# Filler matmuls that keep TensorE active during its waits, with their zero operand, semaphore and PSUM targets

A Trainium2 kernel in raw Bass, reviewed for correctness before it was run.

## The reference

~~~python
import numpy as np
import jax
import jax.numpy as jnp
def _softmax(x, axis=-1):
    return jax.nn.softmax(x, axis=axis)
def _gelu(x):
    return jax.nn.gelu(x, approximate=True)
def _silu(x):
    return jax.nn.silu(x)
def _sigmoid(x):
    return jax.nn.sigmoid(x)
def _layernorm(x, axis=-1, eps=1e-5):
    m = jnp.mean(x, axis=axis, keepdims=True)
    v = jnp.var(x, axis=axis, keepdims=True)
    return (x - m) / jnp.sqrt(v + eps)
def _scatter_add(tgt, idx, src, axis=0):
    return tgt.at[idx].add(src)
def _segment_sum(src, seg, n):
    return jax.ops.segment_sum(src, seg, n)
kernel_name = 'mk_conv_seq_d1_conv_nchw1024_6e6e71'
def setup_inputs(seed: int = 0):
    np.random.seed(seed)
    _w = jnp.asarray
    def _rec_inputs():
        import jax
        import jax.numpy as jnp
        _gk = jax.random.key(seed)
        x = -0.000125 + 0.9999 * jax.random.normal(jax.random.fold_in(_gk, 1), (32, 1024, 32, 32), jnp.float32)
        return x
    x = _rec_inputs()
    def _L0_conv_setup():
        import jax, jax.numpy as jnp
        import numpy as np
        HPLANES = 256
        def _maxpool2(x):
            B, C, H, W = x.shape
            return x.reshape(B, C, H // 2, 2, W // 2, 2).max(axis=(3, 5))
        key = jax.random.key(seed)
        ks = jax.random.split(key, 5)
        B, C, H, W = (32, 1024, 32, 32)
        hp = HPLANES
        std = 0.01
        return {'x': jax.random.normal(ks[0], (B, C, H, W), jnp.float32), 'theta_w': jax.random.normal(ks[1], (hp, C), jnp.float32) * std, 'theta_b': jnp.zeros((hp,), jnp.float32), 'phi_w': jax.random.normal(ks[2], (hp, C), jnp.float32) * std, 'phi_b': jnp.zeros((hp,), jnp.float32), 'g_w': jax.random.normal(ks[3], (hp, C), jnp.float32) * std, 'g_b': jnp.zeros((hp,), jnp.float32), 'z_w': jax.random.normal(ks[4], (C, hp), jnp.float32) * std, 'z_b': jnp.zeros((C,), jnp.float32)}
    _L0_conv_all = _L0_conv_setup()
    _L0_conv_in = {k: v for k, v in _L0_conv_all.items() if k in ('theta_w', 'theta_b', 'phi_w', 'phi_b', 'g_w', 'g_b', 'z_w', 'z_b', )}
    del _L0_conv_all
    return {
        "x": x,
        "L0_conv_theta_w": _L0_conv_in["theta_w"],
        "L0_conv_theta_b": _L0_conv_in["theta_b"],
        "L0_conv_phi_w": _L0_conv_in["phi_w"],
        "L0_conv_phi_b": _L0_conv_in["phi_b"],
        "L0_conv_g_w": _L0_conv_in["g_w"],
        "L0_conv_g_b": _L0_conv_in["g_b"],
        "L0_conv_z_w": _L0_conv_in["z_w"],
        "L0_conv_z_b": _L0_conv_in["z_b"],
    }
def reference(x, L0_conv_theta_w, L0_conv_theta_b, L0_conv_phi_w, L0_conv_phi_b, L0_conv_g_w, L0_conv_g_b, L0_conv_z_w, L0_conv_z_b):
    import jax
    import jax.numpy as jnp
    def _L0_conv_ref(x, theta_w, theta_b, phi_w, phi_b, g_w, g_b, z_w, z_b):
        import jax, jax.numpy as jnp
        import numpy as np
        HPLANES = 256
        def _maxpool2(x):
            B, C, H, W = x.shape
            return x.reshape(B, C, H // 2, 2, W // 2, 2).max(axis=(3, 5))
        B, C, H, W = x.shape
        hp = theta_w.shape[0]
        q = jnp.einsum('bchw,dc->bdhw', x, theta_w) + theta_b[None, :, None, None]
        q = q.reshape(B, hp, H * W)
        xpool = _maxpool2(x)
        k = jnp.einsum('bchw,dc->bdhw', xpool, phi_w) + phi_b[None, :, None, None]
        k = k.reshape(B, hp, -1)
        v = jnp.einsum('bchw,dc->bdhw', xpool, g_w) + g_b[None, :, None, None]
        v = v.reshape(B, hp, -1)
        qk = jnp.einsum('bdn,bdm->bnm', q, k) * hp ** (-0.5)
        p = jax.nn.softmax(qk, axis=-1)
        vp = jnp.einsum('bdm,bnm->bdn', v, p)
        vp = vp.reshape(B, hp, H, W)
        out = jnp.einsum('bdhw,cd->bchw', vp, z_w) + z_b[None, :, None, None]
        return out + x
    def _gn(v, G=32, eps=1e-5):
        B_, C_, H_, W_ = v.shape
        g = v.reshape(B_, G, C_ // G, H_, W_)
        m = jnp.mean(g, axis=(2, 3, 4), keepdims=True)
        s = jnp.var(g, axis=(2, 3, 4), keepdims=True)
        return ((g - m) / jnp.sqrt(s + eps)).reshape(v.shape)
    def _ln_c(v, eps=1e-6):
        m = jnp.mean(v, axis=1, keepdims=True)
        s = jnp.var(v, axis=1, keepdims=True)
        return (v - m) / jnp.sqrt(s + eps)
    def _ln_t(v, eps=1e-5):
        m = jnp.mean(v, axis=-1, keepdims=True)
        s = jnp.var(v, axis=-1, keepdims=True)
        return (v - m) / jnp.sqrt(s + eps)
    def _to_tokens(v):
        B_, C_, H_, W_ = v.shape
        return v.reshape(B_, C_, H_ * W_).transpose(0, 2, 1)
    def _from_tokens(t, like):
        B_, C_, H_, W_ = like.shape
        return t.transpose(0, 2, 1).reshape(B_, C_, H_, W_)
    x = _L0_conv_ref(x, L0_conv_theta_w, L0_conv_theta_b, L0_conv_phi_w, L0_conv_phi_b, L0_conv_g_w, L0_conv_g_b, L0_conv_z_w, L0_conv_z_b)
    return x
_drawn_inputs = setup_inputs
def setup_inputs(seed=0):
    import zlib
    import numpy as np
    out = dict(_drawn_inputs(seed))
    spreads = {'L0_conv_theta_b': (0.0, 0.8),
     'L0_conv_phi_b': (0.0, 0.8),
     'L0_conv_g_b': (0.0, 0.467),
     'L0_conv_z_b': (0.0, 0.1)}
    factors = {'L0_conv_theta_w': 8.0, 'L0_conv_phi_w': 8.0}
    for name, (base, spread) in spreads.items():
        noise = np.random.default_rng([zlib.crc32(name.encode()), seed]).standard_normal(out[name].shape)
        drawn = base * np.exp(spread * noise) if base else spread * noise
        out[name] = jnp.asarray(drawn.astype(out[name].dtype))
    for name, factor in factors.items():
        out[name] = (out[name] * factor).astype(out[name].dtype)
    return out
~~~

## The kernel before

This version passed the check below.

~~~python
import concourse.bass as bass
from concourse import mybir
from contextlib import ExitStack
P = 128
Q = 32
IMAGES = 32
C = 1024
D = 256
SIDE = 32
N = SIDE * SIDE
M = N // 4
KT = C // P
DT = D // P
MT = M // P
H = N // 2
MH = M // 2
NT = H // P
HALVES = 2 * IMAGES
PERIOD = 2
FIRST = 2
TAIL = 4
TURNS = (HALVES - FIRST - TAIL) // PERIOD
CH = 4
KC = KT // CH
XB = 4
XS = 4
SCALE = float(D) ** -0.5
PIECES = 4
WP = KT * D // PIECES
THETA, PHI, G = range(3)
TH_B, PH_B, G_B, Z_B = 0, DT, 2 * DT, 3 * DT
NB = 3 * DT + KT
HI, LO = 0, 1
PRODUCTS = ((HI, HI), (HI, LO), (LO, HI))
HB = H // 2
TB = KT // 2
A11, A12, S4, A22N, S1, S2, S3 = range(7)
B11, B21, T3, B22, T1, T2, T4 = range(7)
B12 = T3
SPLITS = ((B11, T3), (T1, T4 + 1), (T3, T1))
P1, P2, P6, P5, P7, P3, P4 = range(7)
A_TOP, U_TOP, C11, V_BOT, C22, C12, C21 = range(7)
SUMS = 14
def non_local_block(nc, x, theta_wt, phi_wt, g_wt, z_wt, biases, out):
    f32 = mybir.dt.float32
    f32r = mybir.dt.float32r
    ALU = mybir.AluOpType
    ACT = mybir.ActivationFunctionType
    AX = mybir.AxisListType
    x_v = x.rearrange("b (k p) (j n) -> b j p k n", p=P, j=2)
    out_v = out.rearrange("b (k p) (j n) -> b j p k n", p=P, j=2)
    weights_dram = [w.rearrange("(c k p) d -> c p k d", c=PIECES, p=P) for w in (theta_wt, phi_wt, g_wt)]
    z_dram = z_wt.rearrange("(t p) (c n) -> c t p n", p=P, n=WP)
    with ExitStack() as ctx:
        def sb(name, shape, dt):
            return ctx.enter_context(nc.sbuf_tensor(name, shape, dt))
        def sem(name):
            return ctx.enter_context(nc.semaphore(name))
        theta = [sb(f"theta_{s}", [P, KT, D], f32r) for s in ("hi", "lo")]
        phi = [sb(f"phi_{s}", [P, KT, D], f32r) for s in ("hi", "lo")]
        gw = [sb(f"g_{s}", [P, KT, D], f32r) for s in ("hi", "lo")]
        weights = [theta, phi, gw]
        zw = [sb(f"z_{s}", [P, 7, TB * P], f32r) for s in ("hi", "lo")]
        bias = sb("bias", [P, NB], f32)
        phi_bias = sb("phi_bias", [P, DT], f32)
        xb = [sb(f"x{i}", [P, KC, H], f32) for i in range(XB)]
        xs = [[sb(f"x_split_{s}{i}", [P, KC, H], f32r) for s in ("hi", "lo")] for i in range(XS)]
        x_top = [sb(f"x_top{i}", [P, TB, H], f32) for i in range(2)]
        x_bot = sb("x_bot", [P, TB, H], f32)
        pooled = sb("pooled", [P, KT, MH], f32)
        xp = [sb(f"xp_{s}", [P, KT, M], f32r) for s in ("hi", "lo")]
        q = [sb(f"q_{s}", [P, DT, H], f32r) for s in ("hi", "lo")]
        k = [sb(f"k_{s}", [P, DT, M], f32r) for s in ("hi", "lo")]
        vt = [sb(f"vt_{s}", [P, MT, D], f32r) for s in ("hi", "lo")]
        probs = sb("probs", [P, NT, M], f32)
        negmax = sb("negmax", [P, NT], f32)
        rowsum = sb("rowsum", [P, NT], f32)
        rowinv = sb("rowinv", [P, NT], f32)
        pt_raw = sb("pt_raw", [P, MT, H], f32)
        pt = [sb(f"pt_{s}", [P, MT, H], f32r) for s in ("hi", "lo")]
        att_f = sb("att_f", [P, 8, HB], f32)
        att = [sb(f"att_{s}", [P, 7, HB], f32r) for s in ("hi", "lo")]
        bank = [ctx.enter_context(nc.psum_tensor(f"bank{i}", [P, 512], f32)) for i in range(8)]
        q_bank = bank[0:2]
        s_bank = bank[2:4]
        a_bank = bank[4:6]
        k_bank, v_bank = bank[2], bank[6]
        o_y, o_v, o_x = bank[2:4], bank[4:6], bank[6:8]
        w_loaded = [[sem(f"w_loaded{i}{p}") for p in range(PIECES)] for i in range(len(weights))]
        z_loaded = [sem(f"z_loaded{p}") for p in range(PIECES)]
        bias_loaded = sem("bias_loaded")
        x_loaded = [sem(f"x_loaded{i}") for i in range(XB)]
        top_loaded = [[sem(f"top_loaded{i}{j}") for j in range(2)] for i in range(2)]
        bot_loaded = [sem(f"bot_loaded{j}") for j in range(2)]
        top_stored = [sem(f"top_stored{i}") for i in range(2)]
        bot_stored = [sem(f"bot_stored{j}") for j in range(2)]
        top_ready = sem("top_ready")
        bot_ready = sem("bot_ready")
        w_hi = sem("w_hi")
        w_ready = sem("w_ready")
        z_sum = sem("z_sum")
        z_hi = sem("z_hi")
        z_ready = sem("z_ready")
        phi_bias_ready = sem("phi_bias_ready")
        x_hi = sem("x_hi")
        x_ready = sem("x_ready")
        x_used = sem("x_used")
        pooled_done = sem("pooled_done")
        xp_hi = sem("xp_hi")
        xp_ready = sem("xp_ready")
        q_done = sem("q_done")
        q_hi = sem("q_hi")
        q_ready = sem("q_ready")
        k_done = sem("k_done")
        k_hi = sem("k_hi")
        k_ready = sem("k_ready")
        v_done = sem("v_done")
        v_hi = sem("v_hi")
        v_ready = sem("v_ready")
        s_done = sem("s_done")
        max_ready = sem("max_ready")
        exp_done = sem("exp_done")
        inv_done = sem("inv_done")
        p_ready = sem("p_ready")
        pt_raw_done = sem("pt_raw_done")
        pt_hi = sem("pt_hi")
        pt_ready = sem("pt_ready")
        a_done = sem("a_done")
        att_copied = sem("att_copied")
        t_done = sem("t_done")
        att_hi = sem("att_hi")
        att_ready = sem("att_ready")
        o_done = sem("o_done")
        o_added = sem("o_added")
        def raw(t):
            return t.bitcast(f32)
        def flat(t):
            return t[:, :, :].rearrange("p a b -> p (a b)")
        def piece(i, p, part):
            return flat(weights[i][part])[:, p * WP:(p + 1) * WP]
        def staged(i, p):
            if i == PHI:
                return flat((probs, att_f)[p // 2])[:, p % 2 * WP:(p % 2 + 1) * WP]
            return (x_top[0] if i == THETA else x_top[1])[:, p, :]
        def z_sums(i):
            return flat(att_f)[:, i * WP:(i + 1) * WP]
        def steps(eng, step):
            step(0, 0)
            step(0, 1)
            with eng.Fori(0, TURNS) as turn:
                for s in range(FIRST, FIRST + PERIOD):
                    step(turn, s)
            for s in range(FIRST, FIRST + TAIL):
                step(TURNS, s)
        def exists(turn, s, ahead):
            return not isinstance(turn, int) or PERIOD * turn + s + ahead < HALVES
        def begun(turn, s, least):
            return not isinstance(turn, int) or PERIOD * turn + s >= least
        def upto(turn, s, each, more):
            return turn * (PERIOD * each) + (s * each + more)
        def image_of(turn, s, more=0):
            return turn * (PERIOD // 2) + (s // 2 + more)
        def chunk_loads(turn, s, c):
            return turn * (PERIOD * CH // XB * 16) + 16 * ((CH * s + c) // XB + 1)
        def q_banks(turn, s):
            return a_bank if isinstance(turn, int) and PERIOD * turn + s == 1 else q_bank
        def x_chunk(s, c):
            return xb[(CH * s + c) % XB]
        def x_split(s, c):
            return xs[(CH * s + c) % XS]
        block = ctx.enter_context(nc.Block())
        @block.sync
        def _(sp):
            def load_x(turn, s, c):
                if begun(turn, s, 1):
                    if isinstance(turn, int):
                        sp.wait_ge(pooled_done, upto(turn, s, CH, c + 1 - XB))
                    sp.wait_ge(x_ready, upto(turn, s, CH, c + 1 - XB))
                sp.dma_start(x_chunk(s, c)[:, :, :], x_v[image_of(turn, s), s % 2, :, c * KC:(c + 1) * KC, :]).then_inc(
                    x_loaded[(CH * s + c) % XB], 16)
            def load_weights(i, p):
                sp.dma_start(staged(i, p).rearrange("p (k d) -> p k d", d=D), weights_dram[i][p]).then_inc(w_loaded[i][p], 16)
            def load_top(turn, s):
                if begun(turn, s, 2):
                    sp.wait_ge(top_stored[s % 2], turn * (PERIOD // 2 * 32) + 32 * (s // 2))
                else:
                    sp.wait_ge(w_ready, ((THETA, G)[s] + 1) * PIECES)
                for j in (1, 0):
                    sp.dma_start(x_top[s % 2][:, 2 * j:2 * j + 2, :], x_v[image_of(turn, s), s % 2, :, 2 * j:2 * j + 2, :]).then_inc(
                        top_loaded[s % 2][j], 16)
            def load_bot(turn, s):
                for j in range(2):
                    if begun(turn, s, 1):
                        sp.wait_ge(bot_stored[j], upto(turn, s, 16, 0))
                    else:
                        sp.wait_ge(z_ready, 7)
                    sp.dma_start(x_bot[:, 2 * j:2 * j + 2, :], x_v[image_of(turn, s), s % 2, :, TB + 2 * j:TB + 2 * j + 2, :]).then_inc(
                        bot_loaded[j], 16)
            def store_top(turn, s):
                for j in range(2):
                    sp.wait_ge(o_added, upto(turn, s, SUMS, 2 * C12 + j + 1))
                    sp.dma_start(out_v[image_of(turn, s), s % 2, :, 2 * j:2 * j + 2, :], x_top[s % 2][:, 2 * j:2 * j + 2, :]).then_inc(
                        top_stored[s % 2], 16)
            def store_bot(turn, s):
                for j in range(2):
                    sp.wait_ge(o_added, upto(turn, s, SUMS, 2 * C21 + j + 1))
                    sp.dma_start(out_v[image_of(turn, s), s % 2, :, TB + 2 * j:TB + 2 * j + 2, :], x_bot[:, 2 * j:2 * j + 2, :]).then_inc(
                        bot_stored[j], 16)
            for c in range(CH):
                load_weights(THETA, c)
                load_x(0, 0, c)
            for p in range(PIECES):
                load_weights(PHI, p)
            load_x(0, 1, 0)
            load_x(0, 1, 1)
            for p in range(PIECES):
                load_weights(G, p)
            load_x(0, 1, 2)
            load_x(0, 1, 3)
            for p in range(PIECES):
                sp.dma_start(x_bot[:, p, :], z_dram[p // 2, p % 2]).then_inc(z_loaded[p], 16)
            for c in range(CH):
                load_x(0, 2, c)
            def step(turn, s):
                load_top(turn, s)
                if begun(turn, s, 1):
                    load_bot(turn, s - 1)
                if exists(turn, s, 3):
                    for c in range(CH - 1):
                        load_x(turn, s + 3, c)
                if begun(turn, s, 1):
                    store_top(turn, s - 1)
                if exists(turn, s, 3):
                    load_x(turn, s + 3, CH - 1)
                if begun(turn, s, 1):
                    store_bot(turn, s - 1)
            steps(sp, step)
            last = FIRST + TAIL - 1
            load_bot(TURNS, last)
            store_top(TURNS, last)
            store_bot(TURNS, last)
            for j in range(2):
                sp.wait_ge(top_stored[j], IMAGES * 32)
                sp.wait_ge(bot_stored[j], HALVES * 16)
        @block.scalar
        def _(act):
            act.dma_start(bias[:, :], biases).then_inc(bias_loaded, 16)
            def hi_weights(i, p):
                act.wait_ge(w_loaded[i][p], 16)
                nc.scalar.activation(piece(i, p, HI), staged(i, p), ACT.Copy,
                                     scale=SCALE if i == PHI else 1.0).then_inc(w_hi, 1)
            def hi_x(turn, s, c):
                act.wait_ge(x_loaded[(CH * s + c) % XB], chunk_loads(turn, s, c))
                if begun(turn, s, 1) or c >= XS:
                    act.wait_ge(x_used, upto(turn, s, CH, c + 1 - XS))
                nc.scalar.activation(flat(x_split(s, c)[HI]), flat(x_chunk(s, c)), ACT.Copy).then_inc(x_hi, 1)
            def hi_pooled(turn, s, source):
                act.wait_ge(pooled_done, upto(turn, s, CH, CH))
                nc.scalar.activation(xp[HI][:, :, (s % 2) * MH:(s % 2 + 1) * MH], source, ACT.Copy).then_inc(xp_hi, 1)
            def hi_q(turn, s):
                for m in range(DT):
                    if m < DT - 1:
                        act.wait_ge(q_done, upto(turn, s, DT - 1, m + 1))
                    else:
                        act.wait_ge(x_used, upto(turn, s, CH, CH))
                    nc.scalar.activation(q[HI][:, m, :], q_banks(turn, s)[m][:, :], ACT.Identity,
                                         bias=bias[:, TH_B + m:TH_B + m + 1]).then_inc(q_hi, 1)
            def hi_k(image):
                act.wait_ge(k_done, image + 1)
                for m in range(DT):
                    nc.scalar.activation(k[HI][:, m, :], k_bank[:, m * M:(m + 1) * M], ACT.Identity,
                                         bias=phi_bias[:, m:m + 1]).then_inc(k_hi, 1)
            def hi_v(image):
                act.wait_ge(v_done, image + 1)
                nc.scalar.activation(flat(vt[HI]), v_bank[:, :], ACT.Copy).then_inc(v_hi, 1)
            def copy_att(turn, s):
                for m in range(DT):
                    act.wait_ge(a_done, upto(turn, s, DT, m + 1))
                    nc.scalar.activation(att_f[:, m:m + 3:2, :], a_bank[m][:, :].rearrange("p (j n) -> p j n", n=HB), ACT.Identity,
                                         bias=bias[:, G_B + m:G_B + m + 1]).then_inc(att_copied, 1)
            def hi_att(turn, s, group):
                if group:
                    act.wait_ge(t_done, upto(turn, s, 4, 2 + group))
                else:
                    act.wait_ge(att_copied, upto(turn, s, DT, DT))
                a, b = SPLITS[group]
                nc.scalar.activation(att[HI][:, a:b, :], att_f[:, a:b, :], ACT.Copy).then_inc(att_hi, 1)
            def add_bias(tile, i):
                return nc.scalar.activation(tile, tile, ACT.Identity, bias=bias[:, Z_B + i:Z_B + i + 1])
            def bias_top(turn, s):
                for j in range(2):
                    act.wait_ge(top_loaded[s % 2][j], turn * (PERIOD // 2 * 16) + 16 * (s // 2 + 1))
                    for i in (2 * j, 2 * j + 1):
                        last = add_bias(x_top[s % 2][:, i, :], i)
                    last.then_inc(top_ready, 1)
            def bias_bot(turn, s):
                for j in range(2):
                    act.wait_ge(bot_loaded[j], upto(turn, s, 16, 16))
                    for i in (2 * j, 2 * j + 1):
                        last = add_bias(x_bot[:, i, :], TB + i)
                    last.then_inc(bot_ready, 1)
            def hi_z(i, source, scale=1.0):
                nc.scalar.activation(zw[HI][:, i, :], source, ACT.Copy, scale=scale).then_inc(z_hi, 1)
            for c in range(CH):
                hi_weights(THETA, c)
                hi_x(0, 0, c)
            for p in range(PIECES):
                hi_weights(PHI, p)
            hi_x(0, 1, 0)
            hi_pooled(0, 0, pooled[:, :, :])
            hi_x(0, 1, 1)
            act.wait_ge(bias_loaded, 16)
            hi_q(0, 0)
            hi_x(0, 1, 2)
            hi_pooled(0, 1, pt_raw[:, :, :].rearrange("p a (b n) -> p (a b) n", n=MH))
            hi_x(0, 1, 3)
            for p in range(PIECES):
                hi_weights(G, p)
            for i, p in ((A11, 0), (A12, 1), (A22N, 3)):
                act.wait_ge(z_loaded[p], 16)
                hi_z(i, x_bot[:, p, :], -1.0 if i == A22N else 1.0)
            hi_x(0, 2, 0)
            for n, i in enumerate((S1, S3, S2, S4)):
                act.wait_ge(z_sum, n + 1)
                hi_z(i, z_sums(n))
            act.wait_ge(phi_bias_ready, 1)
            hi_k(0)
            hi_x(0, 2, 1)
            def exps(turn, s):
                for i in range(NT):
                    if i % 2 == 0:
                        act.wait_ge(max_ready, upto(turn, s, 2, i // 2 + 1))
                    nc.scalar.activation(probs[:, i, :], s_bank[i // 2][:, (i % 2) * M:(i % 2 + 1) * M], ACT.Exp,
                                         bias=negmax[:, i:i + 1], accum_out=rowsum[:, i:i + 1]).then_inc(exp_done, 1)
            def normalize(turn, s):
                act.wait_ge(inv_done, upto(turn, s, 1, 1))
                for i in range(NT):
                    nc.scalar.activation(probs[:, i, :], probs[:, i, :], ACT.Copy, scale=rowinv[:, i:i + 1]).then_inc(p_ready, 1)
            def hi_pt(turn, s):
                act.wait_ge(pt_raw_done, upto(turn, s, P // Q, P // Q))
                nc.scalar.activation(flat(pt[HI]), flat(pt_raw), ACT.Copy).then_inc(pt_hi, 1)
            def step_first(turn, s):
                exps(turn, s)
                normalize(turn, s)
                hi_v(image_of(turn, s))
                hi_x(turn, s + 2, 2)
                hi_q(turn, s + 1)
                bias_top(turn, s)
                hi_pt(turn, s)
                hi_x(turn, s + 2, 3)
                act.wait_ge(z_ready, 7)
                copy_att(turn, s)
                hi_att(turn, s, 0)
                hi_pooled(turn, s + 2, pooled[:, :, :])
            def step_even(turn, s):
                more, next_x = exists(turn, s, 1), exists(turn, s, 2)
                exps(turn, s)
                normalize(turn, s)
                hi_v(image_of(turn, s))
                hi_att(turn, s - 1, 1)
                hi_att(turn, s - 1, 2)
                if next_x:
                    hi_x(turn, s + 2, 0)
                bias_bot(turn, s - 1)
                if next_x:
                    hi_x(turn, s + 2, 1)
                bias_top(turn, s)
                hi_pt(turn, s)
                if next_x:
                    hi_x(turn, s + 2, 2)
                if more:
                    hi_q(turn, s + 1)
                if next_x:
                    hi_x(turn, s + 2, 3)
                    hi_pooled(turn, s + 2, pooled[:, :, :])
                copy_att(turn, s)
                hi_att(turn, s, 0)
            def step_odd(turn, s):
                more, next_x = exists(turn, s, 1), exists(turn, s, 2)
                exps(turn, s)
                hi_att(turn, s - 1, 1)
                normalize(turn, s)
                hi_att(turn, s - 1, 2)
                if next_x:
                    hi_x(turn, s + 2, 0)
                if next_x:
                    hi_x(turn, s + 2, 1)
                bias_bot(turn, s - 1)
                if next_x:
                    hi_pooled(turn, s + 2, pooled[:, :, :])
                    hi_x(turn, s + 2, 2)
                bias_top(turn, s)
                if more:
                    hi_q(turn, s + 1)
                if next_x:
                    hi_x(turn, s + 2, 3)
                hi_pt(turn, s)
                if more:
                    hi_k(image_of(turn, s, 1))
                copy_att(turn, s)
                hi_att(turn, s, 0)
            def step(turn, s):
                if not begun(turn, s, 1):
                    step_first(turn, s)
                else:
                    (step_even, step_odd)[s % 2](turn, s)
            steps(act, step)
            last = FIRST + TAIL - 1
            hi_att(TURNS, last, 1)
            hi_att(TURNS, last, 2)
            bias_bot(TURNS, last)
        @block.gpsimd
        def _(pool):
            def lo_x(turn, s, c):
                pool.wait_ge(x_hi, upto(turn, s, CH, c + 1))
                if begun(turn, s, 3):
                    pool.wait_ge(pooled_done, upto(turn, s, CH, c + 1))
                hi, lo = x_split(s, c)
                nc.gpsimd.tensor_tensor(flat(lo), flat(x_chunk(s, c)), raw(flat(hi)), ALU.subtract).then_inc(x_ready, 1)
            def lo_pooled(turn, s):
                ms = slice((s % 2) * MH, (s % 2 + 1) * MH)
                pool.wait_ge(xp_hi, upto(turn, s, 1, 1))
                nc.gpsimd.tensor_tensor(xp[LO][:, :, ms], pooled[:, :, :], raw(xp[HI][:, :, ms]),
                                        ALU.subtract).then_inc(xp_ready, 1)
            def lo_pt(turn, s):
                pool.wait_ge(pt_hi, upto(turn, s, 1, 1))
                nc.gpsimd.tensor_tensor(flat(pt[LO]), flat(pt_raw), raw(flat(pt[HI])), ALU.subtract).then_inc(pt_ready, 1)
            def difference(t, a, b):
                nc.gpsimd.tensor_tensor(att_f[:, t, :], att_f[:, a, :], att_f[:, b, :], ALU.subtract).then_inc(t_done, 1)
            def lo_att(turn, s, group):
                a, b = SPLITS[group]
                pool.wait_ge(att_hi, upto(turn, s, 3, group + 1))
                nc.gpsimd.tensor_tensor(att[LO][:, a:b, :], att_f[:, a:b, :], raw(att[HI][:, a:b, :]),
                                        ALU.subtract).then_inc(att_ready, 1)
            def blocks(turn, s):
                pool.wait_ge(att_copied, upto(turn, s, DT, DT))
                difference(T1, B12, B11)
                pool.wait_ge(t_done, upto(turn, s, 4, 1))
                difference(T2, B22, T1)
                lo_att(turn, s, 0)
                pool.wait_ge(t_done, upto(turn, s, 4, 2))
                difference(T4, T2, B21)
                difference(T3, B22, B12)
            for c in range(CH):
                lo_x(0, 0, c)
            lo_pooled(0, 0)
            pool.wait_ge(x_ready, CH + 2)
            lo_x(0, 1, 2)
            lo_x(0, 1, 3)
            lo_x(0, 2, 0)
            lo_x(0, 2, 1)
            def step_first(turn, s):
                lo_x(turn, s + 2, 2)
                lo_pt(turn, s)
                lo_x(turn, s + 2, 3)
                blocks(turn, s)
                lo_pooled(turn, s + 2)
            def step(turn, s):
                if not begun(turn, s, 1):
                    return step_first(turn, s)
                next_x = exists(turn, s, 2)
                lo_att(turn, s - 1, 1)
                lo_att(turn, s - 1, 2)
                if next_x:
                    lo_x(turn, s + 2, 0)
                    lo_x(turn, s + 2, 1)
                    if s % 2:
                        lo_pooled(turn, s + 2)
                        lo_x(turn, s + 2, 2)
                        lo_x(turn, s + 2, 3)
                lo_pt(turn, s)
                if next_x and s % 2 == 0:
                    lo_x(turn, s + 2, 2)
                    lo_x(turn, s + 2, 3)
                    lo_pooled(turn, s + 2)
                blocks(turn, s)
            steps(pool, step)
            last = FIRST + TAIL - 1
            lo_att(TURNS, last, 1)
            lo_att(TURNS, last, 2)
        @block.vector
        def _(dve):
            def lo_weights(i, p):
                dve.wait_ge(w_hi, i * PIECES + p + 1)
                nc.vector.scalar_tensor_tensor(out=piece(i, p, LO), in0=staged(i, p),
                                               scalar=SCALE if i == PHI else 1.0, in1=raw(piece(i, p, HI)),
                                               op0=ALU.mult, op1=ALU.subtract).then_inc(w_ready, 1)
            def max_pool(turn, s, c, target):
                dve.wait_ge(x_loaded[(CH * s + c) % XB], chunk_loads(turn, s, c))
                squares = x_chunk(s, c)[:, :, :].rearrange("p k (r two w tow) -> p (k r) w two tow", two=2, tow=2, w=SIDE // 2)
                nc.vector.tensor_reduce(flat(target)[:, c * KC * MH:(c + 1) * KC * MH].rearrange("p (r w) -> p r w", w=SIDE // 2),
                                        squares, AX.XY, ALU.max).then_inc(pooled_done, 1)
            def lo_q(turn, s):
                for m in range(DT):
                    dve.wait_ge(q_hi, upto(turn, s, DT, m + 1))
                    nc.vector.scalar_tensor_tensor(out=q[LO][:, m, :], in0=q_banks(turn, s)[m][:, :],
                                                   scalar=bias[:, TH_B + m:TH_B + m + 1], in1=raw(q[HI][:, m, :]),
                                                   op0=ALU.add, op1=ALU.subtract).then_inc(q_ready, 1)
            def lo_k(image):
                dve.wait_ge(k_hi, image * DT + DT)
                for m in range(DT):
                    nc.vector.scalar_tensor_tensor(out=k[LO][:, m, :], in0=k_bank[:, m * M:(m + 1) * M],
                                                   scalar=phi_bias[:, m:m + 1], in1=raw(k[HI][:, m, :]),
                                                   op0=ALU.add, op1=ALU.subtract).then_inc(k_ready, 1)
            def lo_v(image):
                dve.wait_ge(v_hi, image + 1)
                nc.vector.tensor_tensor(flat(vt[LO]), v_bank[:, :], raw(flat(vt[HI])), ALU.subtract).then_inc(v_ready, 1)
            def transpose_probs(turn, s, b):
                if b == 0:
                    dve.wait_ge(p_ready, upto(turn, s, NT, NT))
                for a in range(P // Q):
                    src = probs[a * Q:(a + 1) * Q, :, :].rearrange("p i (t b m) -> p i t b m", t=MT, m=Q)[:, :, :, b, :]
                    dst = pt_raw[b * Q:(b + 1) * Q, :, :].rearrange("p t (i a n) -> p i t a n", i=NT, n=Q)[:, :, :, a, :]
                    last = nc.vector.transpose(dst, src)
                last.then_inc(pt_raw_done, 1)
            def add(turn, s, which):
                group, source, rows, cols = ((P1, o_x, 0, 0), (P6, o_x, 0, 1), (P2, o_y, 0, 0), (P5, o_v, 1, 1),
                                             (P7, o_x, 1, 1), (P3, o_v, 0, 1), (P4, o_x, 1, 0))[which]
                for j in range(2):
                    dve.wait_ge(o_done, upto(turn, s, SUMS, 2 * group + j + 1))
                    if which == A_TOP:
                        dve.wait_ge(top_ready, upto(turn, s, 2, j + 1))
                    elif which == C11:
                        dve.wait_ge(o_added, upto(turn, s, SUMS, 2 * A_TOP + j + 1))
                    elif which == V_BOT:
                        dve.wait_ge(bot_ready, upto(turn, s, 2, j + 1))
                    elif which == C22:
                        dve.wait_ge(o_added, upto(turn, s, SUMS, 2 * V_BOT + j + 1))
                    tiles = (x_bot if rows else x_top[s % 2])[:, 2 * j:2 * j + 2, cols * HB:(cols + 1) * HB]
                    nc.vector.tensor_tensor(tiles, source[j][:, :].rearrange("p (i n) -> p i n", n=HB), tiles,
                                            ALU.add).then_inc(o_added, 1)
            def sum_z():
                def z_block(p):
                    return x_bot[:, p, :]
                dve.wait_ge(w_ready, (PHI + 1) * PIECES)
                for p in range(PIECES):
                    dve.wait_ge(z_loaded[p], 16)
                nc.vector.tensor_tensor(z_sums(0), z_block(2), z_block(3), ALU.add).then_inc(z_sum, 1)
                nc.vector.tensor_tensor(z_sums(1), z_block(0), z_block(2), ALU.subtract).then_inc(z_sum, 1)
                dve.wait_ge(z_sum, 1)
                nc.vector.tensor_tensor(z_sums(2), z_sums(0), z_block(0), ALU.subtract).then_inc(z_sum, 1)
                dve.wait_ge(z_sum, 3)
                nc.vector.tensor_tensor(z_sums(3), z_block(1), z_sums(2), ALU.subtract).then_inc(z_sum, 1)
            def lo_z(order):
                sources = ((A11, x_bot[:, 0, :], 0), (A12, x_bot[:, 1, :], 1), (S2, z_sums(2), 5), (S1, z_sums(0), 3),
                           (S3, z_sums(1), 4), (S4, z_sums(3), 6), (A22N, x_bot[:, 3, :], 2))
                for n in order:
                    i, source, at = sources[n]
                    dve.wait_ge(z_hi, at + 1)
                    nc.vector.scalar_tensor_tensor(out=zw[LO][:, i, :], in0=source, scalar=-1.0 if i == A22N else 1.0,
                                                   in1=raw(zw[HI][:, i, :]), op0=ALU.mult, op1=ALU.subtract).then_inc(z_ready, 1)
            def lo_x(c):
                dve.wait_ge(x_hi, CH + c + 1)
                dve.wait_ge(x_ready, CH + c)
                hi, lo = x_split(1, c)
                nc.vector.tensor_tensor(flat(lo), flat(x_chunk(1, c)), raw(flat(hi)), ALU.subtract).then_inc(x_ready, 1)
            for c in range(CH):
                lo_weights(THETA, c)
                max_pool(0, 0, c, pooled)
            max_pool(0, 1, 0, pt_raw)
            max_pool(0, 1, 1, pt_raw)
            lo_x(0)
            for p in range(PIECES):
                lo_weights(PHI, p)
            lo_x(1)
            max_pool(0, 1, 2, pt_raw)
            max_pool(0, 1, 3, pt_raw)
            dve.wait_ge(xp_hi, 2)
            nc.vector.tensor_tensor(xp[LO][:, :, MH:], pt_raw[:, :, :].rearrange("p a (b n) -> p (a b) n", n=MH),
                                    raw(xp[HI][:, :, MH:]), ALU.subtract).then_inc(xp_ready, 1)
            dve.wait_ge(bias_loaded, 16)
            nc.vector.tensor_scalar(phi_bias[:, :], bias[:, PH_B:PH_B + DT], SCALE, None,
                                    ALU.mult).then_inc(phi_bias_ready, 1)
            lo_q(0, 0)
            sum_z()
            dve.wait_ge(phi_bias_ready, 1)
            lo_k(0)
            for p in range(PIECES):
                lo_weights(G, p)
            def max_scores(turn, s):
                for b in range(2):
                    dve.wait_ge(s_done, upto(turn, s, 2, b + 1))
                    nc.vector.tensor_reduce(negmax[:, 2 * b:2 * b + 2], s_bank[b][:, :].rearrange("p (i m) -> p i m", m=M),
                                            AX.X, ALU.max, negate=True).then_inc(max_ready, 1)
            def invert(turn, s):
                dve.wait_ge(exp_done, upto(turn, s, NT, NT))
                nc.vector.reciprocal(rowinv[:, :], rowsum[:, :]).then_inc(inv_done, 1)
            def pool_ahead(turn, s, c):
                if exists(turn, s, 2):
                    if c == 0:
                        dve.wait_ge(xp_ready, upto(turn, s, 1, 2))
                    max_pool(turn, s + 2, c, pooled)
            def step_first(turn, s):
                max_scores(turn, s)
                lo_z((0, 1, 2))
                invert(turn, s)
                lo_z((3, 4))
                transpose_probs(turn, s, 0)
                transpose_probs(turn, s, 1)
                lo_v(image_of(turn, s))
                lo_q(turn, s + 1)
                transpose_probs(turn, s, 2)
                transpose_probs(turn, s, 3)
                lo_z((5, 6))
                for c in range(CH):
                    pool_ahead(turn, s, c)
            def step_even(turn, s):
                max_scores(turn, s)
                pool_ahead(turn, s, 0)
                invert(turn, s)
                pool_ahead(turn, s, 1)
                lo_v(image_of(turn, s))
                transpose_probs(turn, s, 0)
                transpose_probs(turn, s, 1)
                add(turn, s - 1, A_TOP)
                transpose_probs(turn, s, 2)
                transpose_probs(turn, s, 3)
                add(turn, s - 1, U_TOP)
                add(turn, s - 1, C11)
                pool_ahead(turn, s, 2)
                add(turn, s - 1, V_BOT)
                add(turn, s - 1, C22)
                pool_ahead(turn, s, 3)
                add(turn, s - 1, C12)
                lo_q(turn, s + 1)
                add(turn, s - 1, C21)
            def step_odd(turn, s):
                max_scores(turn, s)
                pool_ahead(turn, s, 0)
                invert(turn, s)
                pool_ahead(turn, s, 1)
                add(turn, s - 1, A_TOP)
                transpose_probs(turn, s, 0)
                pool_ahead(turn, s, 2)
                pool_ahead(turn, s, 3)
                add(turn, s - 1, U_TOP)
                transpose_probs(turn, s, 1)
                add(turn, s - 1, C11)
                add(turn, s - 1, V_BOT)
                transpose_probs(turn, s, 2)
                add(turn, s - 1, C22)
                transpose_probs(turn, s, 3)
                add(turn, s - 1, C12)
                if exists(turn, s, 1):
                    lo_q(turn, s + 1)
                add(turn, s - 1, C21)
                if exists(turn, s, 1):
                    lo_k(image_of(turn, s, 1))
            def step(turn, s):
                if not begun(turn, s, 1):
                    step_first(turn, s)
                else:
                    (step_even, step_odd)[s % 2](turn, s)
            steps(dve, step)
            last = FIRST + TAIL - 1
            for which in range(7):
                add(TURNS, last, which)
        @block.tensor
        def _(pe):
            def product(dst, stationary, moving, start, stop, reopens=False):
                for n, (a, b) in enumerate(PRODUCTS):
                    last = nc.tensor.matmul(dst, stationary(a), moving(b), start=start and n == 0,
                                            stop=stop and n == len(PRODUCTS) - 1, skip_group_check=reopens)
                return last
            def project_q(turn, s, c):
                if not exists(turn, s, 0):
                    return
                pe.wait_ge(x_ready, upto(turn, s, CH, c + 1))
                for m in range(DT):
                    for i in range(KC):
                        kt = c * KC + i
                        last = product(q_banks(turn, s)[m][:, :], lambda a: theta[a][:, kt, m * P:(m + 1) * P],
                                       lambda b: x_split(s, c)[b][:, i, :], kt == 0, kt == KT - 1)
                    if c == CH - 1 and m < DT - 1:
                        last.then_inc(q_done, 1)
                last.then_inc(x_used, 1)
            def project_k():
                for m in range(DT):
                    for kt in range(KT):
                        last = product(k_bank[:, m * M:(m + 1) * M], lambda a: phi[a][:, kt, m * P:(m + 1) * P],
                                       lambda b: xp[b][:, kt, :], kt == 0, kt == KT - 1)
                last.then_inc(k_done, 1)
            def project_v():
                for m in range(MT):
                    for kt in range(KT):
                        last = product(v_bank[:, m * D:(m + 1) * D], lambda a: xp[a][:, kt, m * P:(m + 1) * P],
                                       lambda b: gw[b][:, kt, :], kt == 0, kt == KT - 1)
                last.then_inc(v_done, 1)
            def scores(turn, s):
                pe.wait_ge(k_ready, image_of(turn, s, 1) * DT)
                pe.wait_ge(q_ready, upto(turn, s, DT, DT))
                for i in range(NT):
                    for m in range(DT):
                        last = product(s_bank[i // 2][:, (i % 2) * M:(i % 2 + 1) * M],
                                       lambda a: q[a][:, m, i * P:(i + 1) * P], lambda b: k[b][:, m, :],
                                       m == 0, m == DT - 1)
                    if i % 2:
                        last.then_inc(s_done, 1)
            def attend(turn, s):
                pe.wait_ge(v_ready, image_of(turn, s, 1))
                pe.wait_ge(pt_ready, upto(turn, s, 1, 1))
                for m in range(DT):
                    if begun(turn, s, 1):
                        pe.wait_ge(o_added, upto(turn, s - 1, SUMS, 2 * C12 + m + 1))
                    for mt in range(MT):
                        last = product(a_bank[m][:, :], lambda a: vt[a][:, mt, m * P:(m + 1) * P],
                                       lambda b: pt[b][:, mt, :], mt == 0, mt == MT - 1)
                    last.then_inc(a_done, 1)
            def project_out(turn, s, group):
                if not begun(turn, s, 0):
                    return
                zi, bi, banks, opens = ((A11, B11, o_x, True), (A12, B21, o_y, True), (S2, T2, o_x, False),
                                        (S1, T1, o_v, True), (S3, T3, o_x, False), (S4, B22, o_v, False),
                                        (A22N, T4, o_x, False))[group]
                reads = (None, None, A_TOP, None, U_TOP, V_BOT, C22)[group]
                if not begun(turn, s, 1):
                    pe.wait_ge(z_ready, group + 1)
                if group == P1:
                    pe.wait_ge(att_ready, upto(turn, s, 3, 1))
                elif group == P6:
                    pe.wait_ge(att_ready, upto(turn, s, 3, 2))
                elif group == P7:
                    pe.wait_ge(att_ready, upto(turn, s, 3, 3))
                for j in range(2):
                    if reads is not None:
                        pe.wait_ge(o_added, upto(turn, s, SUMS, 2 * reads + j + 1))
                    for i in (2 * j, 2 * j + 1):
                        last = product(banks[j][:, (i % 2) * HB:(i % 2 + 1) * HB], lambda a: zw[a][:, zi, i * P:(i + 1) * P],
                                       lambda b: att[b][:, bi, :], opens and i % 2 == 0, True, True)
                    last.then_inc(o_done, 1)
            for c in range(CH):
                pe.wait_ge(w_ready, THETA * PIECES + c + 1)
                project_q(0, 0, c)
            project_q(0, 1, 0)
            project_q(0, 1, 1)
            pe.wait_ge(w_ready, (PHI + 1) * PIECES)
            pe.wait_ge(xp_ready, 2)
            project_k()
            project_q(0, 1, 2)
            def step_first(turn, s):
                scores(turn, s)
                pe.wait_ge(w_ready, (G + 1) * PIECES)
                project_v()
                project_q(turn, s + 1, 3)
                project_q(turn, s + 2, 0)
                pe.wait_ge(exp_done, upto(turn, s, NT, NT))
                scores(turn, s + 1)
                project_q(turn, s + 2, 1)
                attend(turn, s)
            def step(turn, s):
                if not begun(turn, s, 1):
                    return step_first(turn, s)
                second = not begun(turn, s, 2)
                if not second:
                    scores(turn, s)
                    pe.wait_ge(o_added, upto(turn, s - 1, SUMS, 0))
                if s % 2 == 0:
                    project_v()
                project_q(turn, s + 1, 2 if second else 0)
                if s % 2 == 0:
                    pe.wait_ge(v_ready, image_of(turn, s, 1))
                project_out(turn, s - 1, P1)
                if not second:
                    project_q(turn, s + 1, 1)
                pe.wait_ge(exp_done, upto(turn, s, NT, NT))
                project_out(turn, s - 1, P2)
                project_out(turn, s - 1, P6)
                project_q(turn, s + 1, 3 if second else 2)
                project_out(turn, s - 1, P5)
                project_out(turn, s - 1, P7)
                if not second:
                    project_q(turn, s + 1, 3)
                project_out(turn, s - 1, P3)
                project_out(turn, s - 1, P4)
                if s % 2 and exists(turn, s, 1):
                    pe.wait_ge(xp_ready, upto(turn, s, 1, 3))
                    pe.wait_ge(o_added, upto(turn, s - 1, SUMS, 2 * C11 + 1))
                    project_k()
                attend(turn, s)
            steps(pe, step)
            last = FIRST + TAIL - 1
            pe.wait_ge(o_added, upto(TURNS, last, SUMS, 0))
            for group in range(7):
                project_out(TURNS, last, group)
def kernel(x, L0_conv_theta_w, L0_conv_theta_b, L0_conv_phi_w, L0_conv_phi_b, L0_conv_g_w, L0_conv_g_b,
           L0_conv_z_w, L0_conv_z_b):
    import numpy as np
    import concourse.bacc as bacc
    from concourse.bass_utils import run_bass_kernel_spmd
    def columns(b):
        return np.asarray(b).reshape(-1, P).T
    x = np.asarray(x)
    arrays = {
        "x": np.ascontiguousarray(x.reshape(IMAGES, C, N)),
        "theta_wt": np.ascontiguousarray(np.asarray(L0_conv_theta_w).T),
        "phi_wt": np.ascontiguousarray(np.asarray(L0_conv_phi_w).T),
        "g_wt": np.ascontiguousarray(np.asarray(L0_conv_g_w).T),
        "z_wt": np.ascontiguousarray(np.asarray(L0_conv_z_w).T),
        "biases": np.ascontiguousarray(np.concatenate(
            [columns(L0_conv_theta_b), columns(L0_conv_phi_b), columns(L0_conv_g_b), columns(L0_conv_z_b)], axis=1)),
    }
    nc = bacc.Bacc("TRN2", target_bir_lowering=False, num_devices=1, dynamic_dma_scratch_size=1024)
    f32 = mybir.dt.float32
    args = [nc.dram_tensor(name, a.shape, f32, kind="ExternalInput").ap() for name, a in arrays.items()]
    out = nc.dram_tensor("out", (IMAGES, C, N), f32, kind="ExternalOutput").ap()
    non_local_block(nc, *args, out)
    result = run_bass_kernel_spmd(nc, [arrays], core_ids=[0])
    return result.results[0]["out"].reshape(x.shape)
~~~

## The change

TensorE's clock drops to half rate after an idle window, and this kernel has long TensorE waits at the start, in the second half-image and at the end. The change adds a zeroed bf16 tile `still` and a helper `keep_busy`, which issues matmuls on it into a PSUM bank that holds nothing live. Counts are set per gap: 28, 7 and 8 in the prologue, 16 in the second half, and 9, 3, 14 and 18 around the last half. The results are never read, so the real products should be unchanged and should run at the warm clock.

~~~diff
--- before.py
+++ after.py
@@ -79,8 +79,9 @@
         pt_raw = sb("pt_raw", [P, MT, H], f32)
         pt = [sb(f"pt_{s}", [P, MT, H], f32r) for s in ("hi", "lo")]
         att_f = sb("att_f", [P, 8, HB], f32)
         att = [sb(f"att_{s}", [P, 7, HB], f32r) for s in ("hi", "lo")]
+        still = sb("still", [P, 512], mybir.dt.bfloat16)
         bank = [ctx.enter_context(nc.psum_tensor(f"bank{i}", [P, 512], f32)) for i in range(8)]
         q_bank = bank[0:2]
         s_bank = bank[2:4]
         a_bank = bank[4:6]
@@ -101,8 +102,9 @@
         z_sum = sem("z_sum")
         z_hi = sem("z_hi")
         z_ready = sem("z_ready")
         phi_bias_ready = sem("phi_bias_ready")
+        still_ready = sem("still_ready")
         x_hi = sem("x_hi")
         x_ready = sem("x_ready")
         x_used = sem("x_used")
         pooled_done = sem("pooled_done")
@@ -553,8 +555,9 @@
                 dve.wait_ge(x_hi, CH + c + 1)
                 dve.wait_ge(x_ready, CH + c)
                 hi, lo = x_split(1, c)
                 nc.vector.tensor_tensor(flat(lo), flat(x_chunk(1, c)), raw(flat(hi)), ALU.subtract).then_inc(x_ready, 1)
+            nc.vector.memset(still[:, :], 0.0).then_inc(still_ready, 1)
             for c in range(CH):
                 lo_weights(THETA, c)
                 max_pool(0, 0, c, pooled)
             max_pool(0, 1, 0, pt_raw)
@@ -661,8 +664,11 @@
                 for n, (a, b) in enumerate(PRODUCTS):
                     last = nc.tensor.matmul(dst, stationary(a), moving(b), start=start and n == 0,
                                             stop=stop and n == len(PRODUCTS) - 1, skip_group_check=reopens)
                 return last
+            def keep_busy(dst, times):
+                for _ in range(times):
+                    nc.tensor.matmul(dst[:, :], still[:, :P], still[:, :], start=True, stop=True)
             def project_q(turn, s, c):
                 if not exists(turn, s, 0):
                     return
                 pe.wait_ge(x_ready, upto(turn, s, CH, c + 1))
@@ -727,17 +733,21 @@
                     for i in (2 * j, 2 * j + 1):
                         last = product(banks[j][:, (i % 2) * HB:(i % 2 + 1) * HB], lambda a: zw[a][:, zi, i * P:(i + 1) * P],
                                        lambda b: att[b][:, bi, :], opens and i % 2 == 0, True, True)
                     last.then_inc(o_done, 1)
+            pe.wait_ge(still_ready, 1)
+            keep_busy(o_x[1], 28)
             for c in range(CH):
                 pe.wait_ge(w_ready, THETA * PIECES + c + 1)
                 project_q(0, 0, c)
             project_q(0, 1, 0)
             project_q(0, 1, 1)
+            keep_busy(o_x[1], 7)
             pe.wait_ge(w_ready, (PHI + 1) * PIECES)
             pe.wait_ge(xp_ready, 2)
             project_k()
             project_q(0, 1, 2)
+            keep_busy(o_x[1], 8)
             def step_first(turn, s):
                 scores(turn, s)
                 pe.wait_ge(w_ready, (G + 1) * PIECES)
                 project_v()
@@ -763,23 +773,33 @@
                 if not second:
                     project_q(turn, s + 1, 1)
                 pe.wait_ge(exp_done, upto(turn, s, NT, NT))
                 project_out(turn, s - 1, P2)
+                if second:
+                    keep_busy(a_bank[0], 16)
                 project_out(turn, s - 1, P6)
                 project_q(turn, s + 1, 3 if second else 2)
                 project_out(turn, s - 1, P5)
                 project_out(turn, s - 1, P7)
                 if not second:
                     project_q(turn, s + 1, 3)
+                ending = not exists(turn, s, 1)
+                if ending:
+                    keep_busy(q_bank[0], 9)
                 project_out(turn, s - 1, P3)
+                if ending:
+                    keep_busy(q_bank[0], 3)
                 project_out(turn, s - 1, P4)
+                if ending:
+                    keep_busy(q_bank[0], 14)
                 if s % 2 and exists(turn, s, 1):
                     pe.wait_ge(xp_ready, upto(turn, s, 1, 3))
                     pe.wait_ge(o_added, upto(turn, s - 1, SUMS, 2 * C11 + 1))
                     project_k()
                 attend(turn, s)
             steps(pe, step)
             last = FIRST + TAIL - 1
+            keep_busy(q_bank[0], 18)
             pe.wait_ge(o_added, upto(TURNS, last, SUMS, 0))
             for group in range(7):
                 project_out(TURNS, last, group)
 def kernel(x, L0_conv_theta_w, L0_conv_theta_b, L0_conv_phi_w, L0_conv_phi_b, L0_conv_g_w, L0_conv_g_b,
~~~

## The check

The check is the build for the chip, then a run in the instruction-level simulator with its race detector on. The run must end, and the outputs must be finite and agree with the reference within bounds. The ways it can end:

A. it passes
B. a data race: two accesses to the same memory (SBUF, PSUM or DRAM) that nothing orders, a PSUM bank conflict among them
C. a semaphore race: a wait that different increments can meet, or an increment or clear that is not ordered with a wait and can change what the wait sees
D. deadlock or hang: instructions wait on each other for ever, whether the build finds the cycle, the simulator stops, or the run times out
E. NaN or inf turns up in an output or on the way
F. wrong values: finite, but they differ from the reference by more than the check allows
G. a read of memory that was never written or still holds another tile's data, or an access out of bounds
H. the build refuses the kernel: no space, an operand or instruction that the hardware rules do not allow, or a check of the builder such as low-precision accumulation
I. the chip stops the program with an error

## The review, before the run

**SBUF space (least trusted).** Every tensor is entered into one `ExitStack`, so nothing is freed and the sizes add up. Bytes per partition:
- theta, phi and g, hi and lo: 3 × 16384 = 49152. `zw`: 28672, giving 77824.
- `bias` and `phi_bias`: 64, giving 77888.
- `xb` 16384, `xs` 32768, `x_top` 16384, `x_bot` 8192: 151616.
- `pooled` 4096, `xp` 16384, `q` 8192, `k` 4096, `vt` 4096: 188480.
- `probs` 4096, three statistics 48, `pt_raw` 4096, `pt` 8192: 204912.
- `att_f` 8192, `att` 14336: 227440.

The Trainium skill's page "SBUF — State Buffer" gives 224 KiB (229376 bytes) per partition on trn2, less the DMA-descriptor scratch, which is 16 KiB per partition by default. This kernel sets `dynamic_dma_scratch_size=1024`. Read in the same unit, that leaves 228352 bytes.

The old version leaves 912 bytes free before any padding of its five small tensors. `still = sb("still", [P, 512], mybir.dt.bfloat16)` needs 1024. The new total is 228464, which is 112 bytes too many. The scratch size is unchanged and no buffer shrinks. The version fits only if the scratch is not charged byte for byte against each partition.

**`still` and `still_ready`.** The DVE memset is the only writer and increments once. TensorE waits with `pe.wait_ge(still_ready, 1)` before any filler. Nothing writes the tile again, so there is no race and no unwritten read.

**Bank 7 (`o_x[1]`), 28 + 7 + 8 fillers.** `v_bank` is bank 6, `k_bank` is bank 2, and half 1's q uses banks 4 and 5. Bank 7 is first really used by `project_out(…, P1)` in step 1. That call opens with start on i = 2, which clears the bits set by the fillers, and i = 3 then overwrites. Both writers are TensorE, in program order.

**Bank 4 (`a_bank[0]`), 16 fillers in step 1.**
- Its earlier readers are `hi_q(0,1)`, `lo_q(0,1)` and `copy_att(0,0)`.
- The q reads are closed by `q_ready` in `scores(turn, s + 1)` of the first step.
- The copy is closed through `att_copied`, then `att_hi`, then `att_ready >= 1`, which TensorE awaits in P1 before the fillers.
- The next real writer is P5 on `o_v`, which opens with start. No partial sum is live.

**Bank 0 (`q_bank[0]`), 9 + 3 + 14 + 18 fillers.**
- `ending` is false inside the loop, because `exists` returns true for a symbolic turn.
- With TURNS = 29 it holds only where 58 + s + 1 >= 64, so at s = 5, half 63.
- That step's `scores` has waited for `q_ready >= 128`, after `lo_q` and, through `q_hi`, after `hi_q` had read bank 0.
- `project_q` for half 64 returns early, so the bank is dead.

**Semaphores and deadlock.** The fillers increment nothing, so `o_done`, `x_used` and `a_done` keep their counts. The memset is DVE's first instruction and waits for nothing, so the new wait is always met.

**Open groups.** When the 7 and 8 fillers run, half 1's q groups are open in banks 4 and 5. Bank 7 lies outside their zero regions. Attention's groups in bank 4 and q's groups in bank 0 have been stopped before their fillers.

**Shapes, dtypes and numerics.** The stationary operand is 128 × 128 bf16, the moving operand 128 × 512, and the output one full fp32 bank of 512 columns. Zero products are finite and never read. VectorE's memset writes SBUF, so the PSUM write-width rule does not apply.

The execution order is sound everywhere checked. The doubt is allocation: the 1 KiB tile against 912 bytes. If the scratch is charged differently, the version should pass.

A 0.40, B 0.02, C 0.005, D 0.005, E 0.005, F 0.01, G 0.005, H 0.545, I 0.005

Forecast: H.

## The result

The version was refused by the build.

~~~text
AssertionError: ran out of SBUF while allocating tensor still (dt.bfloat16[128, 512]); need 1024B, have 672B (base=228672, top=229344)
  line 826, in kernel: non_local_block(nc, *args, out)
  line 83, in non_local_block: still = sb("still", [P, 512], mybir.dt.bfloat16)
  line 56, in sb: return ctx.enter_context(nc.sbuf_tensor(name, shape, dt))
~~~

## The repair

A later version passed the same check. Against the failing version:

~~~diff
--- before.py
+++ after.py
@@ -80,7 +80,7 @@
         pt = [sb(f"pt_{s}", [P, MT, H], f32r) for s in ("hi", "lo")]
         att_f = sb("att_f", [P, 8, HB], f32)
         att = [sb(f"att_{s}", [P, 7, HB], f32r) for s in ("hi", "lo")]
-        still = sb("still", [P, 512], mybir.dt.bfloat16)
+        still = sb("still", [P, 256], mybir.dt.bfloat16)
         bank = [ctx.enter_context(nc.psum_tensor(f"bank{i}", [P, 512], f32)) for i in range(8)]
         q_bank = bank[0:2]
         s_bank = bank[2:4]
@@ -667,7 +667,7 @@
                 return last
             def keep_busy(dst, times):
                 for _ in range(times):
-                    nc.tensor.matmul(dst[:, :], still[:, :P], still[:, :], start=True, stop=True)
+                    nc.tensor.matmul(dst[:, :256], still[:, :P], still[:, :], start=True, stop=True)
             def project_q(turn, s, c):
                 if not exists(turn, s, 0):
                     return
@@ -735,18 +735,18 @@
                                        lambda b: att[b][:, bi, :], opens and i % 2 == 0, True, True)
                     last.then_inc(o_done, 1)
             pe.wait_ge(still_ready, 1)
-            keep_busy(o_x[1], 28)
+            keep_busy(o_x[1], 56)
             for c in range(CH):
                 pe.wait_ge(w_ready, THETA * PIECES + c + 1)
                 project_q(0, 0, c)
             project_q(0, 1, 0)
             project_q(0, 1, 1)
-            keep_busy(o_x[1], 7)
+            keep_busy(o_x[1], 14)
             pe.wait_ge(w_ready, (PHI + 1) * PIECES)
             pe.wait_ge(xp_ready, 2)
             project_k()
             project_q(0, 1, 2)
-            keep_busy(o_x[1], 8)
+            keep_busy(o_x[1], 16)
             def step_first(turn, s):
                 scores(turn, s)
                 pe.wait_ge(w_ready, (G + 1) * PIECES)
@@ -775,7 +775,7 @@
                 pe.wait_ge(exp_done, upto(turn, s, NT, NT))
                 project_out(turn, s - 1, P2)
                 if second:
-                    keep_busy(a_bank[0], 16)
+                    keep_busy(a_bank[0], 32)
                 project_out(turn, s - 1, P6)
                 project_q(turn, s + 1, 3 if second else 2)
                 project_out(turn, s - 1, P5)
@@ -784,13 +784,13 @@
                     project_q(turn, s + 1, 3)
                 ending = not exists(turn, s, 1)
                 if ending:
-                    keep_busy(q_bank[0], 9)
+                    keep_busy(q_bank[0], 36)
                 project_out(turn, s - 1, P3)
                 if ending:
-                    keep_busy(q_bank[0], 3)
+                    keep_busy(q_bank[0], 6)
                 project_out(turn, s - 1, P4)
                 if ending:
-                    keep_busy(q_bank[0], 14)
+                    keep_busy(q_bank[0], 28)
                 if s % 2 and exists(turn, s, 1):
                     pe.wait_ge(xp_ready, upto(turn, s, 1, 3))
                     pe.wait_ge(o_added, upto(turn, s - 1, SUMS, 2 * C11 + 1))
@@ -798,7 +798,7 @@
                 attend(turn, s)
             steps(pe, step)
             last = FIRST + TAIL - 1
-            keep_busy(q_bank[0], 18)
+            keep_busy(q_bank[0], 36)
             pe.wait_ge(o_added, upto(TURNS, last, SUMS, 0))
             for group in range(7):
                 project_out(TURNS, last, group)
~~~

## Which parts matter

Each of these was run through the same check:

- the repair without its part at lines 738 to 744 (from `keep_busy(o_x[1], 28)`) of the failing version: passed the check
- the repair without its part at lines 749 to 749 (from `keep_busy(o_x[1], 8)`) of the failing version: passed the check
- the repair without its part at lines 778 to 778 (from `keep_busy(a_bank[0], 16)`) of the failing version: passed the check
- the repair without its part at lines 787 to 801 (from `keep_busy(q_bank[0], 9)`) of the failing version: passed the check
- only the part of the repair at lines 83 to 83 (from `still = sb("still", [P, 512], mybir.dt.bfloat16)`) of the failing version: was refused by the build ("AssertionError: matmul output free dimension mismatch: expected 256 (rhs free dimension), but got 512 /   line 826, in kernel: non_local_block(nc, *args, out) /   line 661, in non_local_block: @block.tensor")
- the repair without its part at lines 670 to 670 (from `nc.tensor.matmul(dst[:, :], still[:, :P], still[:, :], start=True, sto`) of the failing version: was refused by the build ("AssertionError: matmul output free dimension mismatch: expected 256 (rhs free dimension), but got 512 /   line 826, in kernel: non_local_block(nc, *args, out) /   line 661, in non_local_block: @block.tensor")

## Why

The fault is one line: `still = sb("still", [P, 512], mybir.dt.bfloat16)`. It asks for 512 × 2 = 1024 bytes per partition when less than that remains. Every SBUF tensor enters one `ExitStack` through `sb`, so nothing allocated earlier has been released by then.

The float tensors allocated before it come to these bytes per partition:
- `theta`, `phi`, `gw`: 49152
- `zw`: 28672
- `bias`, `phi_bias`: 64
- `xb`, `xs`, `x_top`, `x_bot`: 73728
- `pooled`, `xp`, `q`, `k`, `vt`: 36864
- `probs`, three statistics, `pt_raw`, `pt`: 16432
- `att_f`, `att`: 22528

The sum is 227440. The message reports `base=228672, top=229344`, so 672 bytes are left and the request is 352 bytes too large.

The allocator's base is 1232 bytes above the sum. A natural reading is 1024 bytes for `dynamic_dma_scratch_size=1024`; what the other 208 bytes are is not shown. Rounding the five small tensors up to multiples of 64 bytes turns their 112 bytes into 320, which gives exactly 208. The top lies 32 bytes below 224 KiB (229376). This split fits the numbers, but no run shows the allocator's rule, and the cause of the 32 bytes is not shown. The 672 bytes are the tool's own figure and need no such reading.

The build stops at line 83, inside `sb`, before `non_local_block` allocates PSUM or emits any instruction. This run therefore says nothing about the fillers, their banks or `still_ready`.

The cure is `still = sb("still", [P, 256], mybir.dt.bfloat16)`. It needs 512 bytes, which fits in 672 and leaves 160. This is a true cure: the tile is smaller, and no limit has been moved.

The change of the matmul output to `dst[:, :256]` must go with it. The moving operand `still[:, :]` is now 256 columns wide, and the builder requires the output to match. Two runs decide this. With only the line 83 part, and with the repair lacking its line 670 part, the build refused with "matmul output free dimension mismatch: expected 256 (rhs free dimension), but got 512". The line 670 part is thus a consequence of the cure and does not itself free space.

The new counts have nothing to do with the fault. The repair passed without its changes at 738 to 744, at 749, at 778, and at 787 to 801, each left out in turn. Most counts are doubled, which keeps the number of streamed columns the same when each matmul streams half as many. One goes from 9 to 36, four times. Leaving out all the count changes together, so that only lines 83 and 670 change, is not run; the evidence supports it as the smallest repair.

The passing repair shows the fillers' ordering and bank choices to be acceptable to the check at 256 columns. At the full 512 columns they are not run. Nothing shown measures whether the fillers keep TensorE's clock warm.

## On a chip

No program is built, so nothing reaches a chip. The 224 KiB is a physical limit, but the plain sum of shapes with the tile, 228464 bytes, lies inside it; the 1232 further bytes below the allocator's base carry it past. The Trainium skill's page "SBUF — State Buffer" gives 224 KiB of active memory per partition on trn2, with an unbacked address hole above it. A 1024-byte tile at the reported base would end at 229696, which is 320 bytes past 229376.

## The review in hindsight

The review named the line, the cause and the letter. The deciding step was to add up every tensor in the one `ExitStack`, reach 227440 bytes, and compare the 912 bytes it took to be left with the 1024 requested.

Its remaining-space figure was too generous. The tool had 672 bytes, so the shortfall was 352 and not 112. The review did mark its figure as "before any padding of its five small tensors", but it carried no padding into the total. Any padding would only have strengthened its conclusion.

It still left 0.40 on a pass, resting on the case where the scratch "is charged differently". The reported base, 1232 bytes above the plain sum, agrees with a full 1024-byte charge per partition. Its work on banks and semaphores was not reached by the failing build. It is consistent with the repaired version passing at half the width.

## What to carry to other kernels

When a change adds even a small SBUF tile to a kernel that holds all its tensors for its whole length, add up the bytes per partition and compare them with the 224 KiB that the skill page gives, less the DMA scratch. Leave a margin: here the allocator's base stood 1232 bytes above the plain sum of shapes, 1024 of which may be that scratch, and its top 32 bytes below 224 KiB. When a tile is narrowed to fit, narrow the output of every matmul that streams its whole width as well, since the builder refuses a mismatch.
